# A change to a kernel

A Trainium2 kernel in Tile. Each change is traced through the code before it is run; then its result is given, and at the end why.

## The inputs

From the reference program:

~~~python
kernel_name = 'mk_gnn_preln_d2_gnn_r8_076e07'
~~~

The reference program's inputs, by name, type and shape:

~~~text
x: float32 [6250, 256]
src: int32 [100000]
dst: int32 [100000]
edge_type_6: int32 [100000]
node_type_3: int32 [6250]
L0_gnn_Wk: float32 [3, 256, 256]
L0_gnn_bk: float32 [3, 256]
L0_gnn_Wq: float32 [3, 256, 256]
L0_gnn_bq: float32 [3, 256]
L0_gnn_Wv: float32 [3, 256, 256]
L0_gnn_bv: float32 [3, 256]
L0_gnn_Wa: float32 [3, 256, 256]
L0_gnn_ba: float32 [3, 256]
L0_gnn_rel_pri: float32 [6, 4]
L0_gnn_rel_att: float32 [6, 4, 64, 64]
L0_gnn_rel_msg: float32 [6, 4, 64, 64]
L0_gnn_skip: float32 [3]
L0_gnn_ln_g: float32 [3, 256]
L0_gnn_ln_b: float32 [3, 256]
L1_gnn_W: float32 [256, 256]
L1_gnn_att_src: float32 [4, 64]
L1_gnn_att_dst: float32 [4, 64]
L1_gnn_bias: float32 [256]
L1_gnn_gamma: float32 [256]
L1_gnn_beta: float32 [256]
~~~

## The kernel

This version passes the check below. Parts that the changes do not touch are left out, as marked.

~~~python
# ... lines 1 to 4 stand in the diff
from concourse._compat import with_exitstack
from concourse.masks import make_identity
F32 = mybir.dt.float32
I32 = mybir.dt.int32
BF16 = mybir.dt.bfloat16
AF = mybir.ActivationFunctionType
OP = mybir.AluOpType
AX = mybir.AxisListType
PSUM = bass.MemoryType.PSUM
DRAM = bass.MemoryType.DRAM
P = 128
BIG = 3.0e38
FINITE = 2.9e38
# ... lines 18 to 48 left out
):
    nc = tc.nc
    N, D = x.shape
    E = src.shape[0]
    T = Wk.shape[0]
    R, H = rel_pri.shape
    DK = D // H
    FC = D // P
    BN = P - 2
    NB = -(-N // BN)
    LAST = N - (NB - 1) * BN
    NJ = 7
    WHOLE = E // (P * P)
    REST = E - WHOLE * P * P
    G = 32
    NT = WHOLE * P + P // 2
    EL = NT * P
    TC = NT // 8
    SC = P // H
    SL = EL // SC
    assert D == 256 and H == 4 and DK == 64 and R < 7 and N < 8191 - BN
    assert WHOLE + 1 == NJ and NB <= 50 and REST <= 14 * P and NT % G == 0 and TC <= P and SL * SC == EL
    pers = ctx.enter_context(tc.tile_pool(name="pers", bufs=1))
    dram = ctx.enter_context(tc.tile_pool(name="dram", bufs=1, space=DRAM))
    key_d = dram.tile([1, EL + 2], F32, name="key_d")
    dst_d = dram.tile([1, EL + 2], F32, name="dst_d")
    row_d = dram.tile([1, EL], BF16, name="row_d")
    prev_d = dram.tile([1, EL], F32, name="prev_d")
# ... lines 77 to 86 stand in the diff
    xw_d = dram.tile([N, H * XW], F32, name="xw_d")
    AV = D + 2
    def dap(t, offset, ap):
        a = t[:, :]
        return bass.AP(tensor=a.tensor, offset=a.offset + offset, ap=ap)
    def bcast(a, n, parts=P):
        return bass.AP(tensor=a.tensor, offset=a.offset, ap=[[0, parts], [1, n]])
    ident = pers.tile([P, P], F32, name="ident")
    make_identity(nc, ident)
    ones = pers.tile([P, P], F32, name="ones")
    nc.vector.memset(ones, 1.0)
    ipart_i = pers.tile([P, 1], I32, name="ipart_i")
    nc.gpsimd.iota(ipart_i, pattern=[[0, 1]], base=0, channel_multiplier=1)
    ipart = pers.tile([P, 1], F32, name="ipart")
    nc.vector.tensor_copy(ipart, ipart_i)
    ifree_i = pers.tile([P, P], I32, name="ifree_i")
    nc.gpsimd.iota(ifree_i, pattern=[[1, P]], base=0, channel_multiplier=0)
    ifree = pers.tile([P, P], F32, name="ifree")
# ... lines 105 to 112 stand in the diff
    nhas = pers.tile([P, NB], F32, name="nhas")
    rnrel = pers.tile([P, NB], F32, name="rnrel")
    alpha = pers.tile([P, NB], F32, name="alpha")
    nalpha = pers.tile([P, NB], F32, name="nalpha")
    def norm_stats(pool, a, tag):
        st = pool.tile([P, nc.vector.BN_STATS_DIM], F32, name="st_" + tag)
        nc.vector.bn_stats(out=st, in_=a)
        mv = pool.tile([P, nc.vector.BN_AGGR_DIM], F32, name="mv_" + tag)
        nc.vector.bn_aggr(out=mv, in_=st)
        rs = pool.tile([P, 1], F32, name="rs_" + tag)
        nc.scalar.activation(rs, mv[:, 1:2], AF.Sqrt, bias=eps_t)
        nc.vector.reciprocal(rs, rs)
# ... lines 125 to 133 left out
    def load_types(pool, b):
# ... lines 135 to 140 left out
        oh = pool.tile([T, P], F32, name="ntype_oh")
        nc.vector.tensor_scalar(oh, t[:T], ipart[:T], None, op0=OP.is_equal)
        return t, oh
    def by_type(pool, psum, a, nt, tag):
        ps = psum.tile([P, FC, P], F32, name="nps")
        for c in range(FC):
            nc.tensor.transpose(ps[:, c, :], a[:, c * P : (c + 1) * P], ident)
        m = pool.tile([P, T, FC, P], F32, name=tag)
        for t in range(T):
            nc.vector.scalar_tensor_tensor(
                m[:, t], nt[:, None, :].to_broadcast([P, FC, P]), float(t), ps, op0=OP.is_equal, op1=OP.mult
            )
        return m
    def linear_rows(ps, m, W, oh, bias):
        for t in range(T):
# ... lines 156 to 166 stand in the diff
        nwork = st.enter_context(tc.tile_pool(name="nwork", bufs=2))
        ps_t = st.enter_context(tc.tile_pool(name="ps_t", bufs=1, space=PSUM))
        ps_n = st.enter_context(tc.tile_pool(name="ps_n", bufs=6, space=PSUM))
        W = NJ * P
        RR = 50
        full_rest = REST // P
        def load_edges(a, fill, name):
            t = sbig.tile([P, NJ, P], I32, name=name, tag=name)
# ... lines 175 to 190 left out
        NONE = 8191
        dst_s = load_edges(dst, NONE, "dst_s")
        typ_s = load_edges(edge_type, 7, "typ_s")
        src_s = load_edges(src, 0, "src_s")
# ... lines 195 to 203 left out
        wq_s, wk_s, wv_s = load_w(nconst, Wq, "wq_s"), load_w(nconst, Wk, "wk_s"), load_w(nconst, Wv, "wv_s")
        bk_s, bq_s, bv_s = load_b(nconst, bk, "bk_s"), load_b(nconst, bq, "bq_s"), load_b(nconst, bv, "bv_s")
        ra_s = nconst.tile([P, FC, R, DK], F32, name="ra_s")
        rm_s = nconst.tile([P, FC, R, DK], F32, name="rm_s")
# ... lines 208 to 231 left out
        nt_c = ps_n.tile([P, NB], F32, name="nps")
# ... lines 233 to 237 left out
        for t in range(T):
            one = swork.tile([P, NB], F32, name="one")
# ... lines 240 to 245 left out
        def node_inputs(b):
            xb = xbuf[:, b % XB, :]
            load_rows(xb, x, b)
            nt, oh = load_types(nwork, b)
            mean, rs = norm_stats(nwork, xb, "n")
            hb = nwork.tile([P, D], F32, name="hb")
            nc.vector.tensor_scalar(hb, xb, mean, rs, op0=OP.subtract, op1=OP.mult)
            nc.scalar.activation(hb, hb, AF.Relu)
            store_rows(h_d, b, hb)
            return by_type(nwork, ps_n, hb, nt, "hm"), oh
# ... lines 256 to 264 stand in the diff
                    for t in range(T):
                        for c in range(FC):
                            nc.tensor.matmul(
                                tp[:, o, :], W[:, t, c, cols], m[:, t, c, :], start=(t == 0 and c == 0), stop=False
                            )
# ... lines 270 to 285 stand in the diff
            nc.vector.tensor_copy(dst_f, dst_s)
            past = sbig.tile([P, NB + 1], F32, name="past")
            flat = dst_f.rearrange("q j p -> q (j p)")
            for b in range(NB):
                if b % 2:
                    junk = sort_s[:, 0, :]
                    nc.vector.tensor_scalar(
                        junk, flat, float(b * BN), 0.0, op0=OP.is_ge, op1=OP.add, accum_out=past[:, b : b + 1]
                    )
                else:
                    junk = sort_s[:, 1, :]
                    edge = swork.tile([P, 1], F32, name="edge", bufs=4)
# ... lines 298 to 301 left out
            num_ps = ps_n.tile([NB, 2], F32, name="nps")
# ... lines 303 to 306 left out
            last = sbig.tile([NB, 1], F32, name="last")
# ... lines 308 to 321 left out
            B = [sort_s[:, i, :].rearrange("q (j p) -> q j p", p=P) for i in range(2)]
            A = [sort_s[:, 2, :], sbig.tile([P, W], F32, name="cols1", tag="cols1")]
            word = B[0].bitcast(I32)
# ... lines 325 to 336 left out
            gray_t = sbig.tile([P, W], I32, name="gray_t", tag="gray_t")
# ... lines 338 to 366 left out
                ps = ps_t.tile([P, 8 * P], F32, name="turn")
# ... lines 368 to 415 left out
            def node_in_block(o, d, b, r):
                nc.vector.scalar_tensor_tensor(o, b, -float(BN), d, op0=OP.mult, op1=OP.add)
                far = sbig.tile(list(o.shape), F32, name="far", tag="far")
                nc.vector.tensor_scalar(far, r, 7.0, 1000.0, op0=OP.is_equal, op1=OP.mult)
                nc.vector.tensor_tensor(o, o, far, op=OP.add)
                nc.vector.tensor_scalar(o, o, 1.0, 1000.0, op0=OP.add, op1=OP.min)
                return far
# ... lines 423 to 436 left out
            def store(d, o, t):
                v = t.rearrange("q (j p) -> q j p", p=P)
                nc.sync.dma_start(dap(d, o, [[P, P], [P * P, NJ - 1], [1, P]]), v[:, : NJ - 1, :])
                nc.sync.dma_start(dap(d, o + (NJ - 1) * P * P, [[P, P // 2], [1, P]]), v[: P // 2, NJ - 1, :])
            def load(t, d, o):
                v = t.rearrange("q (j p) -> q j p", p=P)
                nc.sync.dma_start(v[:, : NJ - 1, :], dap(d, o, [[P, P], [P * P, NJ - 1], [1, P]]))
                nc.sync.dma_start(v[: P // 2, NJ - 1, :], dap(d, o + (NJ - 1) * P * P, [[P, P // 2], [1, P]]))
            key_i = sbig.tile([P, W], I32, name="key_i", tag="dst_s")
            nc.vector.tensor_scalar(key_i, wr, 13, None, op0=OP.logical_shift_right)
            key_f = sbig.tile([P, W], F32, name="key_f", tag="typ_s")
            nc.vector.tensor_copy(key_f, key_i)
# ... lines 449 to 455 stand in the diff
            dlr = sbig.tile([P, W], F32, name="dlr", tag="gray_t")
            far = node_in_block(dlr, dr, block_of(dr, "br"), rr)
            nc.vector.scalar_tensor_tensor(drf, far, 16.0, dr, op0=OP.mult, op1=OP.add)
            store(dst_d, 1, drf)
            dlh = sbig.tile([P, W], BF16, name="dlh")
# ... lines 461 to 472 stand in the diff
                nc.vector.tensor_reduce(whole, other.rearrange("q (j p) -> q j p", p=P), AX.X, OP.min)
                nc.sync.dma_start(dap(wd, 0, [[1, P], [P, NJ - 1]]), whole[:, : NJ - 1])
                nc.sync.dma_start(dap(wd, (NJ - 1) * P, [[1, P // 2], [1, 1]]), whole[: P // 2, NJ - 1 :])
            dc = field(wc, 16, NONE, [P, NT], "dc", "dst_s")
# ... lines 477 to 483 stand in the diff
                yield
                ps = turn(lambda j: begins[:, i, j * P : (j + 1) * P])
                nc.vector.tensor_copy(start[:, :, i], ps[:, :NT])
        sort = sort_edges()
        ahead = node_inputs(0)
        for b in range(NB):
            next(sort, None)
            mine, ahead = ahead, node_inputs(b + 1) if b + 1 < NB else None
# ... lines 492 to 688 stand in the diff
        pp = st.enter_context(tc.tile_pool(name="e0p", bufs=8, space=PSUM))
        wa_s, ba_s = load_w(cst, Wa, "wa_s"), load_b(cst, ba, "ba_s")
        gb_s = cst.tile([T, 2, D], F32, name="gb_s")
        nc.scalar.dma_start(gb_s[:, 0, :], ln_g)
        nc.scalar.dma_start(gb_s[:, 1, :], ln_b)
        gw_s = cst.tile([P, FC, D], F32, name="gw_s")
        nc.scalar.dma_start(gw_s, gW.rearrange("(c p) o -> p c o", p=P))
        asd = cst.tile([P, 2, D], F32, name="asd")
        nc.scalar.dma_start(asd[:, 0, :], bcast(att_src, D))
        nc.scalar.dma_start(asd[:, 1, :], bcast(att_dst, D))
        a_sd = cst.tile([P, NB, 2, H], F32, name="a_sd")
# ... lines 700 to 704 left out
        def block(b):
# ... lines 706 to 708 left out
            nt, oh = load_types(wk, b)
# ... lines 710 to 714 left out
            tr = pp.tile([P, D], F32, name="nps")
            linear_rows(tr, m, wa_s, oh, ba_s)
            gb = pp.tile([P, 2, D], F32, name="nps")
# ... lines 718 to 738 left out
            hp = pp.tile([P, FC, P], F32, name="nps")
# ... lines 740 to 743 left out
            wp = pp.tile([P, D], F32, name="nps")
# ... lines 745 to 748 left out
            pr = wk.tile([P, 2, H, DK], F32, name="pr")
# ... lines 750 to 757 left out
        for b in range(NB + 3):
            if b < NB:
                parts.append(block(b))
            for p in parts[::-1]:
                next(p, None)
            parts = parts[-3:]
        es = cst.tile([P, NB, 2 * H], F32, name="es")
        nc.vector.tensor_copy(es[:, :, :H], a_sd[:, :, 1, :])
        nc.vector.tensor_add(es[:, :, H:], a_sd[:, :, 0, :], a_sd[:, :, 1, :])
        nc.vector.scalar_tensor_tensor(es[:, :, H:], es[:, :, H:], 0.2, es[:, :, H:], op0=OP.mult, op1=OP.max)
        for i in range(3):
# ... lines 769 to 776 stand in the diff
    nc.vector.memset(acc1, 0.0)
    with ExitStack() as st:
        C, GT = G, 4
        NC, GC = NT // C, C // GT
        cst = st.enter_context(tc.tile_pool(name="b1k", bufs=1))
        cp = st.enter_context(tc.tile_pool(name="b1c", bufs=2))
        op = st.enter_context(tc.tile_pool(name="b1o", bufs=1))
        rp = st.enter_context(tc.tile_pool(name="b1r", bufs=2 * GC + 3))
        wp = st.enter_context(tc.tile_pool(name="b1w", bufs=2))
        pa = st.enter_context(tc.tile_pool(name="b1a", bufs=1, space=PSUM))
        pt = st.enter_context(tc.tile_pool(name="b1t", bufs=2, space=PSUM))
        pp = st.enter_context(tc.tile_pool(name="b1p", bufs=4, space=PSUM))
        sel = cst.tile([P, 2, P], F32, name="sel")
        for i, (p, sign) in enumerate(((0, -1.0), (P - 1, 1.0))):
            at = cst.tile([P, 1], F32, name="at%d" % i)
# ... lines 792 to 796 left out
        fp = pt.tile([P, 2, NC], F32, name="turn")
# ... lines 798 to 811 left out
            g = groups[i] = rp.tile([P, GT, H, XW], F32, name="rows")
            for j in range(GT):
                gather(g[:, j].rearrange("p h e -> p (h e)"), xw_d, idx[:, i * GT + j, 1:2])
        def chain(c, res):
            tiles = slice(c * C, (c + 1) * C)
            oh = node_by_edge(op, c, BF16)
            rows = cp.tile([P, 2, P], F32, name="rows")
# ... lines 819 to 859 left out
            top = cp.tile([P, H, C], F32, name="top")
            nc.vector.tensor_max(top, e, ad[:, H:, :])
            x = pt.tile([P, P], F32, name="turn")
# ... lines 863 to 871 left out
                ps = pt.tile([1, H, C], F32, name="turn")
# ... lines 873 to 877 left out
                got = cp.tile([1, H, C + 1], F32, name="got")
                flat = lambda v: rev(v.rearrange("p h t -> p (h t)"))
                nc.vector.tensor_tensor_scan(flat(got), flat(whole[:, way]), flat(run), -BIG, OP.add, OP.max)
                into = cp.tile([1, H, C], F32, name="into")
# ... lines 882 to 884 left out
                cps = pt.tile([P, 1], F32, name="turn")
                nc.tensor.transpose(cps, into.rearrange("p h t -> p (h t)"), ident[0:1, 0:1])
                col = cp.tile([P, 1], F32, name="col")
# ... lines 888 to 892 left out
            x = pt.tile([P, P], F32, name="turn")
# ... lines 894 to 897 left out
            ex = cp.tile([P, 2, H, C], F32, name="ex")
# ... lines 899 to 902 left out
                ps = pt.tile([P, H], F32, name="turn")
                nc.tensor.matmul(ps, sel[:, 1, :], res["m"][:, :, C - 1], start=True, stop=False)
                nc.tensor.matmul(ps, sel[:, 0, :], m[:, :, 0], start=False, stop=True)
                scale = cp.tile([P, H], F32, name="scale")
# ... lines 907 to 911 left out
            ends = cp.tile([P, C, H, 2], F32, name="ends")
# ... lines 913 to 918 left out
        res = {}
        for i in range(2 * GC + 3):
            gather_group(i)
        for _ in chain(0, res):
# ... lines 923 to 942 left out
                wv = wp.tile([P, GT, H, AW], F32, name="wrows")
# ... lines 944 to 950 left out
                oh = wp.tile([P, GT, P], F32, name="ebn")
# ... lines 952 to 959 left out
                    ps = pp.tile([P, H, AW], F32, name="aps")
# ... lines 961 to 973 left out
    with ExitStack() as st:
        cst = st.enter_context(tc.tile_pool(name="e1c", bufs=1))
        wk = st.enter_context(tc.tile_pool(name="e1w", bufs=3))
        pp = st.enter_context(tc.tile_pool(name="e1p", bufs=1, space=PSUM))
# ... lines 978 to 994 left out
        den = cst.tile([P, NB, H], F32, name="den")
# ... lines 996 to 1013 left out
        nc.scalar.activation(mu, sum_ps, AF.Copy, scale=1.0 / N)
# ... lines 1015 to 1024 left out
        nc.scalar.activation(sc, var_ps, AF.Sqrt, bias=eps_t, scale=1.0 / N)
# ... lines 1026 to 1052 left out
_OUTS = [((6250, 256), "float32")]
def kernel(**inputs):
# ... lines 1055 to 1061 left out
    for name in _INS:
        a = _np.ascontiguousarray(inputs[name])
        arrays[f"in_{name}_dram"] = a
        args.append(nc.dram_tensor(f"in_{name}_dram", a.shape, _mybir.dt.from_np(a.dtype), kind="ExternalInput").ap())
    for i, (shape, dtype) in enumerate(_OUTS):
        dt = _mybir.dt.from_np(_np.dtype(dtype))
        args.append(nc.dram_tensor(f"out_{i}_dram", shape, dt, kind="ExternalOutput").ap())
# ... lines 1069 to 1071 left out
    got = tuple(r.results[0][f"out_{i}_dram"] for i in range(len(_OUTS)))
    return got[0]
~~~

## The check

Each version is built for the chip and then run in the instruction-level simulator with its race detector on. The run must end, and the outputs must be finite and agree with the reference within bounds. A version can fail by a data race, a semaphore race, a deadlock, NaN or inf, wrong values, a read of memory that it has not written, or a refusal by the build. The simulator fills memory that was never written with NaN and refuses most reads of bytes that still belong to an earlier tile. Tile gives a tile its slot at its first write; tiles of one tag take their slots in the order in which the code first writes them, while other ready work may be reordered; a deadlock over slots is found when the kernel is built.

## Change 1, to the kernel above

~~~diff
--- before.py
+++ after.py
@@ -1,4 +1,4 @@
-from contextlib import ExitStack, nullcontext
+from contextlib import ExitStack
 import concourse.bass as bass
 import concourse.tile as tile
 from concourse import mybir
@@ -77,10 +77,11 @@
     next_d = dram.tile([1, EL], F32, name="next_d")
     wprev_d = dram.tile([1, NT], F32, name="wprev_d")
     wnext_d = dram.tile([1, NT], F32, name="wnext_d")
-    att_d = dram.tile([H, EL], F32, name="att_d")
-    wgt_d = dram.tile([H, EL], F32, name="wgt_d")
-    krel_d = dram.tile([N * R, D], F32, name="krel_d")
-    vrel_d = dram.tile([N * R, D], F32, name="vrel_d")
+    prev0_d = dram.tile([1, EL], F32, name="prev0_d")
+    next0_d = dram.tile([1, EL], F32, name="next0_d")
+    wprev0_d = dram.tile([1, NT], F32, name="wprev0_d")
+    wnext0_d = dram.tile([1, NT], F32, name="wnext0_d")
+    kv_d = dram.tile([N * R, 2 * D], F32, name="kv_d")
     h_d = dram.tile([N, D], F32, name="h_d")
     r_d = dram.tile([N, D], F32, name="r_d")
     XW = DK + 1
@@ -105,8 +106,9 @@
     nc.vector.tensor_copy(ifree, ifree_i)
     eps_t = pers.tile([P, 1], F32, name="eps_t")
     nc.vector.memset(eps_t, EPS)
-    dl = pers.tile([P, NT], F32, name="dl")
-    start = pers.tile([P, NT, 2], F32, name="start")
+    dl = pers.tile([P, NT], BF16, name="dl")
+    same = pers.tile([P, NT], F32, name="same")
+    start = pers.tile([P, NT, 2], BF16, name="start")
     blk = pers.tile([1, NT], I32, name="blk")
     idx = pers.tile([P, NT, 2], I32, name="idx")
     has = pers.tile([P, NB], F32, name="has")
@@ -156,11 +158,19 @@
             for c in range(FC):
                 nc.tensor.matmul(ps, m[:, t, c, :], W[:, t, c, :], start=(t == 0 and c == 0), stop=False)
         nc.tensor.matmul(ps, oh, bias, start=False, stop=True)
-    scorep = tc.tile_pool(name="scorep", bufs=1)
-    scores = scorep.__enter__()
-    qpool = tc.tile_pool(name="qpool", bufs=1)
-    q_all = qpool.__enter__().tile([P, NB, D], F32, name="q_all")
+    qapool = tc.tile_pool(name="qapool", bufs=1)
+    QA = qapool.__enter__().tile([P, NB + 1, AV], F32, name="QA")
+    nc.vector.memset(QA[:, 0, :D], 0.0)
+    nc.vector.memset(QA[:, :, D:], 0.0)
+    l0p = tc.tile_pool(name="l0p", bufs=1)
+    l0c = l0p.__enter__()
+    dl0 = l0c.tile([P, NT], BF16, name="dl0")
+    C = G
+    NC = NT // C
+    cont = l0c.tile([P, NC], F32, name="cont")
+    target = l0c.tile([P, NC], F32, name="target")
     with ExitStack() as st:
+        scores = st.enter_context(tc.tile_pool(name="scorep", bufs=1))
         sbig = st.enter_context(tc.tile_pool(name="sbig", bufs=1))
         swork = st.enter_context(tc.tile_pool(name="swork", bufs=2))
         nconst = st.enter_context(tc.tile_pool(name="nconst", bufs=1))
@@ -256,9 +266,10 @@
         def node_block(b, m, oh):
             qp = ps_n.tile([P, D], F32, name="nps")
             linear_rows(qp, m, wq_s, oh, bq_s)
-            nc.scalar.copy(q_all[:, b, :], qp)
+            nc.scalar.copy(QA[:, b + 1, :D], qp)
             n = rows_of(b)
-            for W, bias, A, table, name in ((wk_s, bk_s, ra_s, krel_d, "k"), (wv_s, bv_s, rm_s, vrel_d, "v")):
+            rel = nwork.tile([P, R, 2, H, DK], F32, name="rel")
+            for i, (W, bias, A, name) in enumerate(((wk_s, bk_s, ra_s, "k"), (wv_s, bv_s, rm_s, "v"))):
                 tp = ps_n.tile([P, FC, P], F32, name="nps")
                 for o in range(FC):
                     cols = slice(o * P, (o + 1) * P)
@@ -270,16 +281,15 @@
                     nc.tensor.matmul(tp[:, o, :], bias[:, cols], oh, start=False, stop=True)
                 ts = nwork.tile([P, FC, P], F32, name=name + "T")
                 nc.scalar.copy(ts, tp)
-                rel = nwork.tile([P, R, H, DK], F32, name=name + "rel")
                 for h in range(H):
                     rows = slice((h % 2) * DK, (h % 2 + 1) * DK)
                     rp = ps_n.tile([P, R, DK], F32, name="nps")
                     nc.tensor.matmul(rp, ts[rows, h // 2, :], A[rows, h // 2], start=True, stop=True)
-                    nc.scalar.copy(rel[:, :, h, :], rp)
-                nc.sync.dma_start(
-                    table[b * BN * R : (b * BN + n) * R, :].rearrange("(n r) d -> n (r d)", r=R),
-                    rel[1 : n + 1].rearrange("p r h e -> p (r h e)"),
-                )
+                    nc.scalar.copy(rel[:, :, i, h, :], rp)
+            nc.sync.dma_start(
+                kv_d[b * BN * R : (b * BN + n) * R, :].rearrange("(n r) d -> n (r d)", r=R),
+                rel[1 : n + 1].rearrange("p r i h e -> p (r i h e)"),
+            )
         def sort_edges():
             sort_s = scores.tile([P, 3, W], F32, name="sort_s", tag="scores")
             dst_f = sbig.tile([P, NJ, P], F32, name="dst_f", tag="dst_f")
@@ -449,7 +459,6 @@
             store(key_d, 1, key_f)
             other = sbig.tile([P, W], F32, name="other", tag="src_s")
             nc.vector.memset(other, 0.0)
-            load(other, key_d, 0)
             dr = field(wr, 16, NONE, [P, W], "dr", "dst_f")
             drf = sbig.tile([P, W], F32, name="drf", tag="cols1")
             rr = field(wr, 13, 7, [P, W], "rr", "tile_no")
@@ -461,12 +470,16 @@
             nc.vector.tensor_copy(dlh, dlr)
             store(row_d, 0, dlh)
             begins = sbig.tile([P, 2, W], F32, name="begins")
-            nc.vector.tensor_tensor(begins[:, 0, :], key_f, other, op=OP.not_equal)
-            for i, (d, wd) in enumerate(((prev_d, wprev_d), (next_d, wnext_d))):
-                load(other, dst_d, 2 * i)
-                nc.vector.tensor_tensor(other, drf, other, op=OP.is_equal)
-                if i == 0:
-                    nc.vector.tensor_scalar(begins[:, 1, :], other, -1.0, 1.0, op0=OP.mult, op1=OP.add)
+            for i, (ids, mine, o, d, wd) in enumerate((
+                (key_d, key_f, 0, prev0_d, wprev0_d),
+                (key_d, key_f, 2, next0_d, wnext0_d),
+                (dst_d, drf, 0, prev_d, wprev_d),
+                (dst_d, drf, 2, next_d, wnext_d),
+            )):
+                load(other, ids, o)
+                nc.vector.tensor_tensor(other, mine, other, op=OP.is_equal)
+                if o == 0:
+                    nc.vector.tensor_scalar(begins[:, i // 2, :], other, -1.0, 1.0, op0=OP.mult, op1=OP.add)
                 nc.vector.tensor_scalar(other, other, 1.0, BIG, op0=OP.subtract, op1=OP.mult)
                 store(d, 0, other)
                 whole = sbig.tile([P, NJ], F32, name="whole%d" % i)
@@ -477,7 +490,37 @@
             rc = field(wc, 13, 7, [P, NT], "rc", "tile_no")
             bc = block_of(dc, "bc")
             nc.vector.tensor_copy(blk, bc[0:1])
-            node_in_block(dl, dc, bc, rc)
+            nc.vector.memset(same[:, 0:1], 0.0)
+            nc.vector.tensor_tensor(same[:, 1:], bc[:, 1:], bc[:, : NT - 1], op=OP.is_equal)
+            keyc = sbig.tile([P, NT], F32, name="keyc", tag="src_s")
+            nc.vector.scalar_tensor_tensor(keyc, dc, 8.0, rc, op0=OP.mult, op1=OP.add)
+            dlf = sbig.tile([P, NT], F32, name="dlf", tag="gray_t")
+            node_in_block(dlf, dc, bc, rc)
+            nc.vector.tensor_copy(dl, dlf)
+            ends_in = sbig.tile([P, 3, NC], F32, name="ends_in")
+            nc.vector.tensor_copy(ends_in[:, 0, :], keyc[:, 0:NT:C])
+            nc.vector.tensor_copy(ends_in[:, 1, :], keyc[:, C - 1 : NT : C])
+            nc.vector.tensor_copy(ends_in[:, 2, :], dlf[:, C - 1 : NT : C])
+            ends_ps = ps_n.tile([P, 3, NC], F32, name="nps")
+            for i, p in enumerate((0, P - 1, P - 1)):
+                nc.tensor.matmul(
+                    ends_ps[:, i, :], ident[:, p : p + 1].to_broadcast([P, P]), ends_in[:, i, :], start=True, stop=True
+                )
+            ends = sbig.tile([P, 3, NC], F32, name="ends")
+            nc.vector.tensor_copy(ends, ends_ps)
+            nc.vector.memset(cont, 0.0)
+            nc.vector.tensor_tensor(cont[:, 1:], ends[:, 0, 1:], ends[:, 1, : NC - 1], op=OP.is_equal)
+            nc.vector.tensor_tensor(target, ends[:, 0, :], ends[:, 1, :], op=OP.is_equal)
+            nc.vector.tensor_tensor(target, target, cont, op=OP.mult)
+            nc.vector.tensor_scalar(target, target, -1.0, 1.0, op0=OP.mult, op1=OP.add)
+            nc.vector.tensor_tensor(target[:, 1:], target[:, 1:], ends[:, 2, : NC - 1], op=OP.mult)
+            nc.vector.tensor_tensor(
+                keyc.rearrange("p (c t) -> p c t", t=C),
+                keyc.rearrange("p (c t) -> p c t", t=C),
+                ends[:, 1, :, None].to_broadcast([P, NC, C]),
+                op=OP.not_equal,
+            )
+            nc.vector.tensor_tensor(dl0, keyc, dlf, op=OP.mult)
             nc.vector.tensor_scalar(idx[:, :, 1], wc, NONE, None, op0=OP.bitwise_and)
             nc.vector.scalar_tensor_tensor(idx[:, :, 0], idx[:, :, 1], float(R), rc, op0=OP.mult, op1=OP.add)
             for i in range(2):
@@ -492,197 +535,322 @@
             node_block(b, *mine)
         for _ in sort:
             pass
-    att = scores.tile([P, NT, H], F32, name="att", tag="scores")
     def node_by_edge(pool, c, dtype=F32):
         a = pool.tile([P, G, P], BF16, name="nbe")
         nc.sync.dma_start(a.rearrange("p g e -> p (g e)"), dap(row_d, c * G * P, [[0, P], [1, G * P]]))
         o = a if dtype == BF16 else pool.tile([P, G, P], dtype, name="nbe_oh")
         nc.vector.tensor_scalar(o, a, ipart, None, op0=OP.is_equal)
         return o
-    def from_block(ps, oh, table, t, done):
-        after = tc.issue_after(done[-8]) if len(done) >= 8 else nullcontext()
-        with after:
-            b = nc.tensor.value_load(blk[0:1, t : t + 1], min_val=0, max_val=NB - 1)
-        rows = table[:, bass.ds(b, 1), :].rearrange("p a d -> p (a d)")
-        done.append(nc.tensor.matmul(ps, oh, rows, start=True, stop=True).ins)
     def gather(to, table, index):
         nc.gpsimd.indirect_dma_start(
             out=to, out_offset=None, in_=table[:, :], in_offset=bass.IndirectOffsetOnAxis(ap=index, axis=0)
         )
-    def to_rows(work, psum, a, d):
-        for c in range(8):
-            ps = psum.tile([TC, H, P], F32, name="tps")
-            for h in range(H):
-                nc.tensor.transpose(ps[:, h, :], a[:, c * TC : (c + 1) * TC, h], ident)
-            s = work.tile([TC, H, P], F32, name="trow")
-            nc.scalar.copy(s, ps)
-            nc.sync.dma_start(dap(d, c * TC * P, [[P, TC], [EL, H], [1, P]]), s)
-    def from_rows(work, psum, d, a):
-        for c in range(8):
-            s = work.tile([TC, H, P], F32, name="trow")
-            nc.sync.dma_start(s, dap(d, c * TC * P, [[P, TC], [EL, H], [1, P]]))
-            ps = psum.tile([P, H, TC], F32, name="tps")
-            for h in range(H):
-                nc.tensor.transpose(ps[:, h, :], s[:, h, :], ident[:TC, :TC])
-            nc.scalar.copy(a[:, c * TC : (c + 1) * TC, :].rearrange("p t h -> p h t"), ps)
-    class Segments:
-        def __init__(self, big, small, psum, ids):
-            self.big, self.small, self.psum = big, small, psum
-            key = self.load(ids, 1, "sc0")
-            other = self.load(ids, 0, "sc1")
-            self.eqp = big.tile([P, SL], F32, name="sc2")
-            nc.vector.tensor_tensor(self.eqp, key, other, op=OP.is_equal)
-            other = self.load(ids, 2, "sc1")
-            self.eqn = big.tile([P, SL], F32, name="sc3")
-            nc.vector.tensor_tensor(self.eqn, key, other, op=OP.is_equal)
-            whole = small.tile([P, 1], F32, name="whole")
-            nc.vector.tensor_tensor(whole, key[:, 0:1], key[:, SL - 1 : SL], op=OP.is_equal)
-            self.flags = small.tile([P, 2], F32, name="flags")
-            nc.vector.tensor_mul(self.flags[:, 0:1], whole, self.eqp[:, 0:1])
-            nc.vector.tensor_mul(self.flags[:, 1:2], whole, self.eqn[:, SL - 1 : SL])
-        def load(self, ids, shift, name):
-            t = self.big.tile([P, SL], F32, name=name)
-            for h in range(H):
-                nc.sync.dma_start(t[h * SC : (h + 1) * SC], dap(ids, shift, [[SL, SC], [1, SL]]))
-            return t
-        def neg(self, eq, name):
-            t = self.big.tile([P, SL], F32, name=name)
-            nc.vector.tensor_scalar(t, eq, 1.0, BIG, op0=OP.subtract, op1=OP.mult)
-            return t
-        def scan(self, o, keep, a, back, op0, op1, start):
-            rev = (lambda v: v[:, ::-1]) if back else (lambda v: v)
-            nc.vector.tensor_tensor_scan(rev(o), rev(keep), rev(a), start, op0, op1)
-            end = 0 if back else SL - 1
-            pair = self.small.tile([P, 2], F32, name="pair")
-            nc.vector.tensor_copy(pair[:, 0:1], o[:, end : end + 1])
-            flag = self.flags[:, 1:2] if back else self.flags[:, 0:1]
-            if op0 == OP.add:
-                nc.vector.tensor_scalar(pair[:, 1:2], flag, 1.0, BIG, op0=OP.subtract, op1=OP.mult)
-            else:
-                nc.vector.tensor_copy(pair[:, 1:2], flag)
-            ps = self.psum.tile([1, 2, P], F32, name="cps")
-            for i in range(2):
-                nc.tensor.transpose(ps[:, i, :], pair[:, i : i + 1], ident)
-            row = self.small.tile([1, 2, P], F32, name="crow")
-            nc.vector.tensor_copy(row, ps)
-            got = self.small.tile([1, P], F32, name="cgot")
-            nc.vector.tensor_tensor_scan(
-                rev(got), rev(row[:, 1, :]), rev(row[:, 0, :]), start, op0, OP.max if op1 == OP.max else OP.add
+    with ExitStack() as st:
+        GT = 4
+        NL, L = 12, 6
+        cst = st.enter_context(tc.tile_pool(name="a0k", bufs=1))
+        cp = st.enter_context(tc.tile_pool(name="a0c", bufs=1))
+        op = st.enter_context(tc.tile_pool(name="a0o", bufs=2))
+        wp = st.enter_context(tc.tile_pool(name="a0w", bufs=2))
+        pq = st.enter_context(tc.tile_pool(name="a0q", bufs=2, space=PSUM))
+        pt = st.enter_context(tc.tile_pool(name="a0t", bufs=3, space=PSUM))
+        pp = st.enter_context(tc.tile_pool(name="a0p", bufs=3, space=PSUM))
+        ring = cst.tile([P, NL, L + 1, D], F32, name="ring")
+        def slot(t):
+            return L - 1 - (t // NL) % L
+        gathered, scored, used = [0], [0], [0]
+        def gather_more():
+            while gathered[0] < NT:
+                t = gathered[0]
+                if t - NL >= scored[0] or t - NL * (L - 1) >= used[0]:
+                    return
+                gather(
+                    ring[:, t % NL, slot(t) : slot(t) + 2, :].rearrange("p a d -> p (a d)"), kv_d, idx[:, t, 0:1]
+                )
+                gathered[0] += 1
+        def ordered(ins):
+            tc.declare_no_dep(ins.ins, group="blocks", reason="the TensorE reads q before it makes the sums")
+            tc.add_to_no_dep_group("blocks", ins.ins)
+        top_row = cst.tile([P, 1], F32, name="top_row")
+        keep = cst.tile([P, 1], F32, name="keep")
+        nc.vector.tensor_scalar(top_row, ipart, 0.0, None, op0=OP.is_equal)
+        nc.vector.tensor_scalar(keep, top_row, -1.0, 1.0, op0=OP.mult, op1=OP.add)
+        run_m = cst.tile([1, 2, H, C], F32, name="run_m")
+        run_s = cst.tile([1, 2, H, C], F32, name="run_s")
+        whole = cst.tile([1, 2, H, C], F32, name="whole")
+        nc.vector.memset(run_m, -BIG)
+        nc.vector.memset(whole, -BIG)
+        nc.vector.memset(run_s, 0.0)
+        wend_m = cst.tile([1, NC], F32, name="wend_m")
+        nc.sync.dma_start(wend_m, dap(wprev0_d, C - 1, [[0, 1], [C, NC]]))
+        wend_s = cst.tile([1, NC], F32, name="wend_s")
+        nc.scalar.activation(wend_s, wend_m, AF.Exp)
+        def flat(v, back):
+            v = v.rearrange("p h t -> p (h t)")
+            return v[:, ::-1] if back else v
+        def chain(c, res):
+            keeps = cp.tile([P, 2, P], F32, name="keeps", bufs=2)
+            for i, (d, wd) in enumerate(((prev0_d, wprev0_d), (next0_d, wnext0_d))):
+                for h in range(H):
+                    nc.sync.dma_start(keeps[h * C : (h + 1) * C, i, :], dap(d, c * C * P, [[P, C], [1, P]]))
+                nc.sync.dma_start(
+                    whole[:, i, :, 1 - i : C - i], dap(wd, c * C + i, [[0, 1], [0, H], [1, C - 1]])
+                )
+            keeps_s = cp.tile([P, 2, P], F32, name="keeps_s")
+            nc.scalar.activation(keeps_s, keeps, AF.Exp)
+            whole_s = cp.tile([1, 2, H, C], F32, name="whole_s")
+            nc.scalar.activation(whole_s, whole, AF.Exp)
+            att = cp.tile([P, H, C], F32, name="att", bufs=2)
+            for k in range(0, C, 8):
+                t0 = c * C + k
+                oh = []
+                for i in range(0, 8, GT):
+                    near = op.tile([P, GT, P], BF16, name="near")
+                    nc.sync.dma_start(
+                        near.rearrange("p g e -> p (g e)"), dap(row_d, (t0 + i) * P, [[0, P], [1, GT * P]])
+                    )
+                    oh.append(op.tile([P, GT, P], F32, name="nbe"))
+                    nc.vector.tensor_scalar(oh[-1], near, ipart, None, op0=OP.is_equal)
+                _, bs = nc.values_load_multi_w_load_instructions(
+                    blk[0:1, t0 : t0 + 8],
+                    engines=[mybir.EngineType.PE],
+                    min_val=0,
+                    max_val=NB - 1,
+                    skip_runtime_bounds_check_because="blk is at most NB - 1",
+                )
+                for j in range(0, 8, 2):
+                    t = t0 + j
+                    qe = pq.tile([P, 2, D], F32, name="qe")
+                    for i in range(2):
+                        ordered(
+                            nc.tensor.matmul(
+                                qe[:, i, :],
+                                oh[j // GT][:, j % GT + i, :],
+                                QA[:, 1:, :D][:, bass.ds(bs[j + i], 1), :].rearrange("p a d -> p (a d)"),
+                                start=True,
+                                stop=True,
+                            )
+                        )
+                    pr = wp.tile([P, 2, H, DK], F32, name="pr")
+                    lane = t % NL
+                    nc.vector.tensor_tensor(
+                        pr.rearrange("p t h e -> p t (h e)"), ring[:, lane : lane + 2, slot(t), :], qe, op=OP.mult
+                    )
+                    nc.vector.tensor_reduce(
+                        att[:, :, k + j : k + j + 2].rearrange("p h t -> p t h"), pr, AX.X, OP.add
+                    )
+                    scored[0] = t + 2
+                    gather_more()
+                    yield
+            x = pt.tile([P, P], F32, name="turn")
+            nc.tensor.transpose(x, att.rearrange("p h t -> p (h t)"), ident)
+            yield
+            a = cp.tile([P, P], F32, name="a")
+            nc.scalar.copy(a, x)
+            yield
+            def scans(a, flags, whole, run, op0, op1, init, late):
+                rev = lambda v, back: v[:, ::-1] if back else v
+                one = [cp.tile([P, P], F32, name="one%d" % i) for i in range(2)]
+                for i in range(2):
+                    nc.vector.tensor_tensor_scan(rev(one[i], i), rev(flags[:, i, :], i), rev(a, i), init, op0, op1)
+                yield
+                ps = pt.tile([1, 2, H, C], F32, name="turn")
+                for i in range(2):
+                    nc.tensor.transpose(
+                        ps[:, i].rearrange("p h t -> p (h t)"), one[i][:, 0:1] if i else one[i][:, P - 1 : P], ident
+                    )
+                late()
+                yield
+                for i in range(2):
+                    nc.scalar.copy(run[:, i, :, 1 - i : C - i], ps[:, i, :, i : C - 1 + i])
+                last = cp.tile([1, H], F32, name="last")
+                nc.scalar.copy(last, ps[:, 0, :, C - 1])
+                yield
+                into = cp.tile([1, 2, H, C], F32, name="into")
+                for i in range(2):
+                    nc.vector.tensor_tensor_scan(
+                        flat(into[:, i], i), flat(whole[:, i], i), flat(run[:, i], i), init, op0, op1
+                    )
+                yield
+                cps = pt.tile([P, 2], F32, name="turn")
+                for i in range(2):
+                    nc.tensor.transpose(
+                        cps[:, i : i + 1], into[:, i].rearrange("p h t -> p (h t)"), ident[0:1, 0:1]
+                    )
+                end = cp.tile([1, H], F32, name="end" + op0.name, bufs=2)
+                wend = (wend_m if op0 == OP.add else wend_s)[:, c : c + 1]
+                nc.vector.scalar_tensor_tensor(end, into[:, 0, :, C - 1], wend, last, op0=op0, op1=op1)
+                yield
+                col = cp.tile([P, 2], F32, name="col")
+                nc.scalar.copy(col, cps)
+                yield
+                both = [cp.tile([P, P], F32, name="both%d" % i) for i in range(2)]
+                for i in range(2):
+                    nc.vector.tensor_tensor_scan(
+                        rev(both[i], i), rev(flags[:, i, :], i), rev(a, i), col[:, i : i + 1], op0, op1
+                    )
+                return both, end
+            def hand_on_maximum():
+                if c:
+                    nc.vector.tensor_copy(run_m[:, 0, :, 0], before["max"])
+            before = dict(res)
+            both, top = yield from scans(a, keeps, whole, run_m, OP.add, OP.max, -BIG, hand_on_maximum)
+            m = cp.tile([P, P], F32, name="m")
+            nc.vector.tensor_max(m, both[0], both[1])
+            nc.vector.tensor_scalar(m, m, -FINITE, FINITE, op0=OP.max, op1=OP.min)
+            ex = cp.tile([P, P], F32, name="ex")
+            nc.vector.tensor_sub(ex, a, m)
+            yield
+            nc.scalar.activation(ex, ex, AF.Exp)
+            carry = None
+            if c:
+                mps = pt.tile([1, H, C], F32, name="turn")
+                nc.tensor.transpose(mps.rearrange("p h t -> p (h t)"), m[:, 0:1], ident)
+                yield
+                carry = cp.tile([1, H], F32, name="carry")
+                nc.vector.tensor_tensor(carry, before["max"], mps[:, :, 0], op=OP.subtract)
+                nc.scalar.activation(carry, carry, AF.Exp, scale=cont[0:1, c : c + 1])
+            def hand_on_sum():
+                if c:
+                    nc.vector.tensor_tensor(carry, carry, before["sum"], op=OP.mult)
+                    nc.vector.tensor_copy(run_s[:, 0, :, 0], carry)
+            yield
+            both, total = yield from scans(ex, keeps_s, whole_s, run_s, OP.mult, OP.add, 0.0, hand_on_sum)
+            den = cp.tile([P, P], F32, name="den")
+            nc.vector.tensor_sub(den, both[1], ex)
+            nc.vector.tensor_add(den, den, both[0])
+            w = cp.tile([P, P], F32, name="w")
+            nc.vector.reciprocal(w, den)
+            if c:
+                dps = pt.tile([1, H, C], F32, name="turn")
+                nc.tensor.transpose(dps.rearrange("p h t -> p (h t)"), w[:, 0:1], ident)
+            yield
+            nc.vector.tensor_mul(w, w, ex)
+            yield
+            x = pt.tile([P, P], F32, name="turn")
+            nc.tensor.transpose(x, w, ident)
+            if c:
+                nc.vector.tensor_tensor(carry, carry, dps[:, :, 0], op=OP.mult)
+                nc.vector.tensor_scalar(carry, carry, 1.0, cont[0:1, c : c + 1], op0=OP.subtract, op1=OP.mult)
+            yield
+            wt = cp.tile([P, H, C], F32, name="wt", bufs=2)
+            nc.scalar.copy(wt, x.rearrange("p (h t) -> p h t", h=H))
+            res["max"], res["sum"], res["w"] = top, total, wt
+            if c:
+                fps = pt.tile([P, H], F32, name="turn")
+                nc.tensor.matmul(fps, ones[0:1, :], carry, start=True, stop=True)
+                factor = cp.tile([P, H], F32, name="factor", bufs=2)
+                nc.scalar.activation(factor, fps, AF.Identity, bias=ones[:, 0:1])
+                res["factor"] = factor
+        state = {"hot": None, "regs": {}}
+        def one_hots(t):
+            o = wp.tile([P, GT, P], F32, name="ebn")
+            nc.vector.tensor_tensor(
+                o,
+                ifree[:, None, :].to_broadcast([P, GT, P]),
+                dl0[:, t : t + GT, None].to_broadcast([P, GT, P]),
+                op=OP.is_equal,
             )
-            into = self.small.tile([1, P], F32, name="cinto")
-            nc.vector.memset(into, 0.0)
-            if back:
-                nc.vector.tensor_copy(into[:, : P - 1], got[:, 1:])
-            else:
-                nc.vector.tensor_copy(into[:, 1:], got[:, : P - 1])
-            cp = self.psum.tile([P, 1], F32, name="cps")
-            nc.tensor.transpose(cp, into, ident[0:1, 0:1])
-            col = self.small.tile([P, 1], F32, name="ccol")
-            nc.vector.tensor_copy(col, cp)
-            nc.vector.tensor_tensor_scan(rev(o), rev(keep), rev(a), col, op0, op1)
-        def maximum(self, a):
-            f = self.big.tile([P, SL], F32, name="sc4")
-            self.scan(f, self.neg(self.eqp, "sc1"), a, False, OP.add, OP.max, -BIG)
-            m = self.big.tile([P, SL], F32, name="sc5")
-            self.scan(m, self.neg(self.eqn, "sc1"), f, True, OP.add, OP.max, -BIG)
-            return m
-        def total(self, a):
-            f = self.big.tile([P, SL], F32, name="sc4")
-            self.scan(f, self.eqp, a, False, OP.mult, OP.add, 0.0)
-            u = self.big.tile([P, SL], F32, name="sc1")
-            nc.vector.scalar_tensor_tensor(u, self.eqn, 1.0, f, op0=OP.subtract, op1=OP.mult)
-            s = self.big.tile([P, SL], F32, name="sc5")
-            self.scan(s, self.eqn, u, True, OP.mult, OP.subtract, 0.0)
-            return s
-    def load_scan(big, d, name):
-        t = big.tile([P, SL], F32, name=name)
-        nc.sync.dma_start(t, dap(d, 0, [[SL, P], [1, SL]]))
-        return t
-    def store_scan(d, t):
-        nc.sync.dma_start(dap(d, 0, [[SL, P], [1, SL]]), t)
-    def aggregate(table, word, w, extra, acc, width, name):
-        with ExitStack() as st:
-            gp = st.enter_context(tc.tile_pool(name=name + "g", bufs=6))
-            wp = st.enter_context(tc.tile_pool(name=name + "w", bufs=4))
-            pp = st.enter_context(tc.tile_pool(name=name + "p", bufs=8, space=PSUM))
-            for t in range(0, NT, 2):
-                if t % 8 == 0:
-                    _, block_of = nc.values_load_multi_w_load_instructions(
+            return o
+        def bulk(c, w, factor):
+            wvs, sums = {}, {}
+            hot = {}
+            def weigh(j):
+                t = c * C + j
+                if j % GT == 0:
+                    wvs[j // GT] = wp.tile([P, GT, AV], F32, name="wrows")
+                    nc.scalar.copy(wvs[j // GT][:, :, D:], start[:, t : t + GT, :])
+                wv = wvs[j // GT]
+                v = ring[:, t % NL, slot(t) + 1, :]
+                for h in range(H):
+                    cols = slice(h * DK, (h + 1) * DK)
+                    nc.scalar.activation(wv[:, j % GT, cols], v[:, cols], AF.Copy, scale=w[:, h, j : j + 1])
+                used[0] = t + 1
+                gather_more()
+            def add(j):
+                t = c * C + j
+                a = QA[:, bass.ds(state["regs"][t], 1), :].rearrange("p a d -> p (a d)")
+                ordered(
+                    nc.vector.scalar_tensor_tensor(a, a, same[:, t : t + 1], sums.pop(j), op0=OP.mult, op1=OP.add)
+                )
+                del state["regs"][t]
+            weigh(0)
+            weigh(1)
+            hot[0] = one_hots(c * C)
+            if c:
+                t = c * C - 1
+                _, (at,) = nc.values_load_multi_w_load_instructions(
+                    blk[0:1, t : t + 1],
+                    engines=[mybir.EngineType.PE, mybir.EngineType.DVE],
+                    min_val=0,
+                    max_val=NB - 1,
+                    skip_runtime_bounds_check_because="blk is at most NB - 1",
+                )
+                move = wp.tile([P, P], F32, name="move", bufs=1)
+                nc.vector.tensor_scalar(
+                    move, ifree, target[:, c : c + 1], top_row, op0=OP.is_equal, op1=OP.mult
+                )
+                a = QA[:, bass.ds(at, 1), :].rearrange("p a d -> p (a d)")
+                ps = pp.tile([P, AV], F32, name="aps")
+                nc.tensor.matmul(ps, move, a, start=True, stop=True)
+                yield
+                moved = wp.tile([P, AV], F32, name="moved", bufs=1)
+                nc.vector.tensor_tensor(
+                    moved[:, :D].rearrange("p (h e) -> p h e", h=H),
+                    ps[:, :D].rearrange("p (h e) -> p h e", h=H),
+                    factor[:, :, None].to_broadcast([P, H, DK]),
+                    op=OP.mult,
+                )
+                nc.scalar.copy(moved[:, D:], ps[:, D:])
+                ordered(nc.vector.scalar_tensor_tensor(a, a, keep, moved, op0=OP.mult, op1=OP.add))
+                yield
+            for j in range(C):
+                t = c * C + j
+                if j % 8 == 0:
+                    _, bs = nc.values_load_multi_w_load_instructions(
                         blk[0:1, t : t + 8],
                         engines=[mybir.EngineType.DVE],
                         min_val=0,
                         max_val=NB - 1,
                         skip_runtime_bounds_check_because="blk is at most NB - 1",
                     )
-                g = gp.tile([P, 2, D], F32, name="rows")
-                for i in range(2):
-                    gather(g[:, i, :], table, idx[:, t + i, word : word + 1])
-                wv = wp.tile([P, 2, width], F32, name="wrows")
-                nc.scalar.copy(wv[:, :, D:], extra[:, t : t + 2, :])
-                for i in range(2):
-                    nc.vector.tensor_tensor(
-                        wv[:, i, :D].rearrange("p (h e) -> p h e", h=H),
-                        g[:, i, :].rearrange("p (h e) -> p h e", h=H),
-                        w[:, t + i, :, None].to_broadcast([P, H, DK]),
-                        op=OP.mult,
-                    )
-                for i in range(2):
-                    oh = wp.tile([P, P], F32, name="ebn")
-                    nc.vector.tensor_scalar(oh, ifree, dl[:, t + i : t + i + 1], None, op0=OP.is_equal)
-                    ps = pp.tile([P, width], F32, name="aps")
-                    nc.tensor.matmul(ps, oh, wv[:, i, :], start=True, stop=True)
-                    a = acc[:, bass.ds(block_of[t % 8 + i], 1), :].rearrange("p a d -> p (a d)")
-                    nc.vector.tensor_tensor(a, a, ps, op=OP.add)
-    with ExitStack() as st:
-        cp = st.enter_context(tc.tile_pool(name="a0c", bufs=2))
-        gp = st.enter_context(tc.tile_pool(name="a0g", bufs=8))
-        wp = st.enter_context(tc.tile_pool(name="a0w", bufs=3))
-        pp = st.enter_context(tc.tile_pool(name="a0p", bufs=4, space=PSUM))
-        done = []
-        for c in range(NT // G):
-            oh = node_by_edge(cp, c)
-            for j in range(0, G, 2):
-                t = c * G + j
-                kr = gp.tile([P, 2, D], F32, name="kr")
-                qe = pp.tile([P, 2, D], F32, name="qe")
-                for i in range(2):
-                    gather(kr[:, i, :], krel_d, idx[:, t + i, 0:1])
-                    from_block(qe[:, i, :], oh[:, j + i, :], q_all, t + i, done)
-                pr = wp.tile([P, 2 * H, DK], F32, name="pr")
-                nc.vector.tensor_tensor(
-                    pr.rearrange("p h e -> p (h e)"), kr.rearrange("p t d -> p (t d)"),
-                    qe.rearrange("p t d -> p (t d)"), op=OP.mult,
-                )
-                nc.vector.tensor_reduce(att[:, t : t + 2, :].rearrange("p t h -> p (t h)"), pr, AX.X, OP.add)
-    qpool.__exit__(None, None, None)
-    with ExitStack() as st:
-        big = st.enter_context(tc.tile_pool(name="m0b", bufs=1))
-        small = st.enter_context(tc.tile_pool(name="m0s", bufs=2))
-        psum = st.enter_context(tc.tile_pool(name="m0p", bufs=3, space=PSUM))
-        to_rows(small, psum, att, att_d)
-        seg = Segments(big, small, psum, key_d)
-        a = load_scan(big, att_d, "sc6")
-        m = seg.maximum(a)
-        fin = big.tile([P, SL], F32, name="sc1")
-        nc.vector.tensor_scalar(fin, m, -FINITE, FINITE, op0=OP.max, op1=OP.min)
-        nc.vector.tensor_tensor(m, m, fin, op=OP.is_equal)
-        nc.vector.tensor_mul(m, m, fin)
-        nc.vector.tensor_sub(a, a, m)
-        nc.scalar.activation(a, a, AF.Exp)
-        s = seg.total(a)
-        nc.vector.reciprocal(s, s)
-        nc.vector.tensor_mul(a, a, s)
-        store_scan(wgt_d, a)
-        from_rows(small, psum, wgt_d, att)
+                    for i in range(8):
+                        state["regs"][t + i] = bs[i]
+                if j + 2 < C:
+                    weigh(j + 2)
+                if j % GT == 2 and j + 2 < C:
+                    hot[j // GT + 1] = one_hots(t + 2)
+                ps = sums[j] = pp.tile([P, AV], F32, name="aps")
+                nc.tensor.matmul(
+                    ps, hot[j // GT][:, j % GT, :], wvs[j // GT][:, j % GT, :], start=True, stop=True
+                )
+                if j % 8 != 0 and j:
+                    add(j - 1)
+                if j % 8 == 7:
+                    add(j)
+                yield
+        res = {}
+        gather_more()
+        for _ in chain(0, res):
+            pass
+        for c in range(NC):
+            todo = bulk(c, res["w"], res.get("factor"))
+            ahead = chain(c + 1, res) if c + 1 < NC else iter(())
+            for k in range(C // 2):
+                next(ahead, None)
+                if k in (1, 3) or k % 2 and k > 4:
+                    next(todo, None)
+            for _ in todo:
+                next(ahead, None)
+            for _ in ahead:
+                pass
+    acc0 = QA[:, :NB, :]
     adst = pers.tile([P, NB, 3, 2 * H], BF16, name="adst")
-    acc0p = tc.tile_pool(name="acc0p", bufs=1)
-    acc0 = acc0p.__enter__().tile([P, NB, AV], F32, name="acc0")
-    nc.vector.memset(acc0, 0.0)
-    aggregate(vrel_d, 0, att, start, acc0, AV, "b0")
     nc.vector.tensor_scalar(has, acc0[:, :, D + 1], 0.0, None, op0=OP.is_gt)
     nc.vector.tensor_scalar(nhas, acc0[:, :, D + 1], 0.0, None, op0=OP.is_equal)
     nc.vector.tensor_scalar(rnrel, acc0[:, :, D], 1.0, None, op0=OP.max)
     nc.vector.reciprocal(rnrel, rnrel)
+    nc.vector.tensor_mul(rnrel, rnrel, has)
     with ExitStack() as st:
         cst = st.enter_context(tc.tile_pool(name="e0c", bufs=1))
         wk = st.enter_context(tc.tile_pool(name="e0w", bufs=3))
@@ -769,8 +937,8 @@
             nc.vector.tensor_copy(adst[:, :, i, :], es)
             if i < 2:
                 nc.vector.tensor_tensor(es, es, adst[:, :, i, :], op=OP.subtract)
-    acc0p.__exit__(None, None, None)
-    scorep.__exit__(None, None, None)
+    l0p.__exit__(None, None, None)
+    qapool.__exit__(None, None, None)
     AW = DK + 2
     l1c = ctx.enter_context(tc.tile_pool(name="l1", bufs=1))
     acc1 = l1c.tile([P, NB, H, AW], F32, name="acc1")
~~~

### Trace

1. Hunks in order.
- The import drops `nullcontext`.
- DRAM gains four flag tables and `kv_d` [N·R, 512]; `att_d`, `wgt_d`, `krel_d` and `vrel_d` go.
- `dl` and `start` become BF16; `same` is new.
- `QA` [P, NB+1, 258] replaces `q_all` and `acc0`; `dl0`, `cont` and `target` are new.
- `node_block` writes q to `QA[:, b + 1, :D]` and one `rel` tile to `kv_d`.
- The first `load(other, key_d, 0)` moves into a four-trip flag loop.
- The sort tail adds `keyc` (tag `src_s`), `dlf` (tag `gray_t`) and `ends_ps` (tag `nps`).
- Scoring, softmax and aggregation become `chain` and `bulk`, with `ring`, PSUM tags `qe`, `turn`, `aps` and the no-dependency group "blocks". The `issue_after` throttle on TensorE loads goes.
- `rnrel` is multiplied by `has`, and the pool exits change.

2. Numbers. N = 6250 and BN = 126 give NB = 50. WHOLE = 6 gives NT = 832, C = 32, NC = 26, AV = 258.

3. Space. PSUM holds `qe` 2 × 2048 B, `turn` 3 banks and `aps` 3 × 1032 B: 8 banks of 8. SBUF per partition: `QA` 52,632, `ring` 12·7·1024 = 86,016, `a0w` about 18,000, `a0c` about 12,000, `a0o` 6,144, the rest of `a0k` about 3,400, `l0p` about 1,900, printed `pers` tiles about 24,000. That is about 204,000 B, or 199 KiB, against about 208 KiB usable. In the sort phase `QA` adds 1,432 B over `q_all` while the scores tag shrinks from 13,312 to 10,752 B.

4. Flag tables. `other` is memset, then loaded at offsets 0 and 2. Are `key_d[0]` and `key_d[EL + 1]` written? Their writers are left out; the removed `Segments.load` read those same two elements of the same tensor. The unloaded corner of `other` holds 0 or −BIG, both finite. `whole` is read from `wd` at `c * C + i` for 31 elements, so c = 25, i = 1 ends at 831 = NT − 1. `wend_m` ends at 31 + 25·32 = 831.

5. Ring overwrite. Tile t keeps K at slot s = 5 − (t//12) mod 6 and V at s + 1. Tile t + 12 writes s − 1 and s, over K of t, and `t - NL >= scored[0]` holds it back. V of t is first overwritten by tile t + 60, held back by `t - NL * (L - 1) >= used[0]`. At the wrap, t = 72 writes slots 5 and 6: V of t = 12 and V of t = 0, both covered. With t even, lanes `lane : lane + 2` share one slot.

6. Is each gather traced before its score? Step k of `chain(c + 1)` scores up to t = 32c + 33 + 2k and needs `used` > 32c + 2k − 27. `used` starts at 32c, enough through k = 13. k = 15 needs more than 32c + 3, and `bulk` has reached 32c + 7 by k = 13. `chain(0)` needs t ≤ 31 < 60. No score reads an ungathered slot.

7. Slots. Two `nbe` tiles are live per eight edge tiles, with `bufs=2`. `wrows` and `ebn` group g + 1 are written at j = 4g + 2, after group g − 1 was last read at j = 4g − 1. `wt`, `factor`, `endadd` and `endmult` have two slots for chunks c and c + 1. `both0` is rewritten after `tensor_max` has consumed it. At most `dps` and `x` are live of three `turn` slots, and at most two `aps` await an `add`. No cycle appears.

8. Values. Flags are 0 or −BIG, so their Exp is 1 or 0. −BIG + −BIG gives −inf inside the scans, each time followed by a max with a finite value. `carry` is Exp of a value ≤ 0 when `cont` is 1, and Exp(0) otherwise. `dl0` sends the chunk's last key to row 0; `move` sends row 0 to `target` and `keep` clears it. After chunk 25 nothing moves row 0. E ≤ 100,096 and EL = 106,496 leave 6,400 spare places, so the tail would be padding; the padding lines are left out. Values 0 to 127 and 1000 are exact in BF16. `QA[:, 0, :D]` and `QA[:, :, D:]` are memset, so `a * same` reads written bytes.

9. Operands. GpSimd touches no PSUM. Each VectorE instruction has at most one PSUM tensor input (`ends_ps`, `qe`, `mps`, `dps`, `ps`, `sums`). The three `ends_ps` matmuls are each `start=True, stop=True` on disjoint columns, so clearing bits loses no partial sum. `move` has two fp32 pointer scalars. On the zero-step stationary operand `ident[:, p : p + 1].to_broadcast`, and on register counts for TensorE loads without `issue_after`, the Trainium skill does not say. The later reader of the BF16 `dl` is left out.

10. TensorE reads of q against VectorE writes of `QA`. Block b's sum overwrites `QA[b]`, the q of block b − 1. Tiles are sorted by destination, so `chain(c + 1)` reads `QA[b + 1]` or higher while `bulk(c)` writes at most `QA[b]`. Earlier reads of q of b − 1 feed `pr`, `att`, `wt`, `wv`, the sum matmul and then `add`. That data chain closes this pair.

11. VectorE against itself. `ordered` runs `tc.declare_no_dep(ins.ins, group="blocks", ...)` and then `tc.add_to_no_dep_group("blocks", ins.ins)`. It wraps the q matmuls, every `add` and the `keep`/`moved` write. Each `add` therefore declares no dependency on a group that already holds the earlier `add`s.
- E/NB is many tiles per block, so tiles 6 and 7 share block 0.
- At j = 7 the code emits `add(6)` and then `add(7)` with nothing between. `add(7)` reads, with `same` = 1, the 258 columns that `add(6)` has just written.
- Does another path order them? `add(7)` waits on `sums[7]`. That matmul takes the `aps` slot of `sums[4]`, so it follows `add(4)` only.
- Registers from the block load give no order between the two either.
- The removed `nc.vector.tensor_tensor(a, a, ps, op=OP.add)` kept its tracked read-after-write wait; the replacement drops it.
- The Trainium skill, "VectorE: DVE Perf Modes", states that the pipeline drain does not make a same-engine read-after-write safe, and that with no semaphore the next instruction sees the tail of the written tile stale. It also notes that one intervening VectorE instruction removed the effect in measurement, but this pair has none in the traced order.

This is an unordered write and read of the same SBUF bytes.

12. Remaining places. The `keep`/`moved` write and the first `add` of the chunk form the same pair when the block continues. The `move` matmul and the `has`/`rnrel` reads of `acc0` are outside the group and keep their dependencies. Pools close in stack order, `l0p` before `qapool`.

13. Weighing. Space, slots, ring indices and values close. The two operand questions of step 9 stay open but show no printed violation. The pair in step 11 occurs in chunk 0, and again every eight tiles where the two tiles share a block, and precedes any comparison of outputs. The run is expected to stop on a data race in `QA` between consecutive `add` instructions; a pass would need the group to leave same-engine pairs ordered, which the printed lines do not show.

Verdict before the run: it fails with a data race (chance of passing: 24 in 100).

### Result

The version failed with a data race.

~~~text
RaceCondition: Single-core race (core 0)
READ(QA_105) without proper synchronization with prior op WRITE(QA_105) which is DVE instruction #991, but this READ is only synchronized with DVE instructions through #989.
Prior Instruction I-6279 : DVE TensorScalarPtr wait:S[PE_49]>=2480 out=[dt.float32@QA_105_set:R[DVE_tmp_51326][[13158, 128], [1, 258]]] in=[dt.float32@QA_105_set:R[DVE_tmp_51326][[13158, 128], [1, 258]], dt.float32@same_93_set:[[832, 128], [1, 1]], dt.float32@aps_6247_set:[[258, 128], [1, 258]]] op0=AluOpType.mult reverse0=False op1=AluOpType.add reverse1=False apply_transpose=False is_tensor_scalar_addr=False is_scalar_tensor_tensor=True is_tensor_tensor_scan=False negate_second_output=False  update:S[DVE_49]++1
Current Instruction I-6339 : DVE TensorScalarPtr wait:S[PE_49]>=2482 out=[dt.float32@QA_105_set:R[DVE_tmp_51340][[13158, 128], [1, 258]]] in=[dt.float32@QA_105_set:R[DVE_tmp_51340][[13158, 128], [1, 258]], dt.float32@same_93_set+1:[[832, 128], [1, 1]], dt.float32@aps_6277_set:[[258, 128], [1, 258]]] op0=AluOpType.mult reverse0=False op1=AluOpType.add reverse1=False apply_transpose=False is_tensor_scalar_addr=False is_scalar_tensor_tensor=True is_tensor_tensor_scan=False negate_second_output=False  update:S[DVE_49]++1
~~~

## Trying a fix

Step 11 found it: I-6339 reads in `QA_105` what I-6279 (DVE #991) wrote, synchronized only through #989. Its PE_49 waits do not order them. The repair needs separate groups for reads and sums, waived only against each other; this also covers step 12's `keep`/`moved` pair.

~~~diff
--- before.py
+++ after.py
@@ -569,7 +569,7 @@
                 )
                 gathered[0] += 1
-        def ordered(ins):
-            tc.declare_no_dep(ins.ins, group="blocks", reason="the TensorE reads q before it makes the sums")
-            tc.add_to_no_dep_group("blocks", ins.ins)
+        def ordered(ins, mine="block_sums", other="block_reads"):
+            tc.declare_no_dep(ins.ins, group=other, reason="the TensorE reads q before it makes the sums")
+            tc.add_to_no_dep_group(mine, ins.ins)
         top_row = cst.tile([P, 1], F32, name="top_row")
         keep = cst.tile([P, 1], F32, name="keep")
@@ -630,5 +630,7 @@
                                 start=True,
                                 stop=True,
-                            )
+                            ),
+                            mine="block_reads",
+                            other="block_sums",
                         )
                     pr = wp.tile([P, 2, H, DK], F32, name="pr")
~~~

Each `add` and each `keep`/`moved` write now keeps its dependency on the earlier VectorE writes of `QA`, while the q matmuls and the sums still skip each other. The data chain of step 10 orders that pair. No tile or slot is added. The risks are that the group calls treat membership differently from their printed use, and that a later fault in values or waits was hidden. A pass is more likely than not. Chance of passing: 80 in 100.

The patched version produced NaN or inf.

~~~text
NonfiniteError: den_41293 has 256 nonfinite elements, 0.78125%
~~~

### A second try, on top of the first

The race is gone, and a fault that it hid now shows. The message counts 256 bad elements as 0.78125%, so 32,768 in all. Neither printed `den` tile has that size; its writer is likely in a left-out line. One printed slip fits a single row. `dl0` sends each chunk's last key to row 0, and only the next chunk's `move` and `keep` clear it. After chunk 25 nothing does, so row 0 of the last block keeps sums and a start count, `has` may become 1 there, and a row that is no node, formerly zero, enters the node stage. The repair must empty partition 0 of `acc0` before its first reader; a memset also removes NaN, which a product would keep.

~~~diff
--- before.py
+++ after.py
@@ -848,4 +848,5 @@
                 pass
     acc0 = QA[:, :NB, :]
+    nc.vector.memset(QA[0:1, :NB, :], 0.0)
     adst = pers.tile([P, NB, 3, 2 * H], BF16, name="adst")
     nc.vector.tensor_scalar(has, acc0[:, :, D + 1], 0.0, None, op0=OP.is_gt)
~~~

Row 0 holds no node, so zeroing it returns that row to what the earlier accumulator had, and the memset keeps its tracked order after the sums and before `has`. It costs no space. The last key is likely padding, so no node's sum is lost. The weak point is the link to `den`, whose writer is left out: row 0 should be finite, and the bad row may come from elsewhere, so failure is more likely than not. Chance of passing: 32 in 100.

The patched version passed the check.

The run confirms that separate groups remove the race and that zeroing row 0 removes the nonfinite values; the patched version was not run on a chip. The patch cures both faults, keeps the read-sum overlap and gives up no part of the change. What the 32,768 elements are, and how row 0 reaches them, remain guesses at left-out lines: a tile of the shape of the second layer's `ex`, [P, 2, H, C], has as many, 256 to a partition. The memset clears row 0 of all 50 blocks, so the run does not single out the last block either; that rests on the printed `move` and `keep`. Were the last key a real node, its sum would still be lost.

## Why change 1 failed

The deciding rule for the first fault is in the Trainium skill, "VectorE: DVE Perf Modes": the pipeline drain does not make a same-engine read after write safe, so this pair needs a wait or an explicit drain. Before the change, `nc.vector.tensor_tensor(a, a, ps, op=OP.add)` was in no group and kept that wait. The exemption that remains, between the q matmuls and the sums, rests on the data chain from q to the sums.

The second fault has another rule: a scratch row that the loop empties only at the start of the next chunk must also be emptied after the last one if that one fills it too, unless nothing reads it. The old accumulator needed none, since its one-hots came from `dl` and not from `dl0`, which sends a key to row 0.

Whether a chip would be harmed by the race is open (not run). The skill measured stale reads of a one-column scalar operand and of a copy of a tile's tail alone, and one intervening VectorE instruction removed them. Each `add` reads all 258 columns, a case unlike both.

The trace in hindsight. Step 11 decided the first fault with the right cause. It followed `add(6)` and `add(7)`; the checker stopped earlier, at `add(0)` and `add(1)`, between which `one_hots` is traced. That tiles 6 and 7 share a block was a guess about the data. Step 11 also states the skill's measurement too broadly: the stale tail was seen by a copy of the tail alone, not by any next instruction.

Step 8 noticed that "After chunk 25 nothing moves row 0" but let it pass, because the tail would be padding. Padding loses no node's sum, yet it still fills the row. Step 13's "values close" was therefore wrong: once the race was gone, the run met nonfinite values, and zeroing that row removed them.

Step 5 says "V of t is first overwritten by tile t + 60": for tiles at slot 5 it is t + 72, which the guard also covers. It also says that tile t + 12 writes over K of t: for tiles at slot 0, tile t + 12 writes slots 5 and 6 and leaves that K alone, so the guard is only stricter than needed there.

The results settle step 9's doubts for the build and the simulator: the broadcast `ident` operand and the TensorE register loads were accepted. Step 12's `keep`/`moved` pair was not reached by the first run, which stopped in chunk 0; the patched version keeps both instructions and orders them.

To carry over. When a change exempts instructions from dependency tracking through a group, list every pair inside that group, the same-engine pairs included. In-place accumulations into one tile must not be exempt from a group that they also join, unless something else orders them. When a loop parks a partial result in a scratch row for its next trip to clear, ask who clears it after the last trip, even if its contents are padding.
